# A change to a kernel

A Trainium2 kernel in raw Bass. Each change is traced through the code before it is run; then its result is given, and at the end why.

## The inputs

The reference program's inputs, by name, type and shape:

~~~text
x: float32 [4, 512, 256]
ctx_1024: float32 [4, 1024, 256]
mask_1x1xSxS2_ik0: int32 [1, 1, 512, 1024]
L0_attn_w_qkv: float32 [256, 3072]
L0_attn_w_o: float32 [1024, 256]
L0_attn_log_p: float32 [16, 1, 1]
L0_attn_log_a: float32 [16, 1, 1]
L0_attn_w1: float32 [32, 32]
L0_attn_b1: float32 [32]
L0_attn_w2: float32 [32, 16]
L0_attn_b2: float32 [16]
L0_xattn_Wq: float32 [256, 256]
L0_xattn_Wk: float32 [256, 256]
L0_xattn_Wv: float32 [256, 256]
L0_xattn_Wo: float32 [256, 256]
L0_xattn_bo: float32 [256]
L0_ffn_Wq: float32 [256, 512]
L0_ffn_Wk: float32 [256, 512]
L0_ffn_Ws: float32 [256, 40]
L0_ffn_Wd: float32 [256, 40]
L0_ffn_Wv: float32 [5, 256, 64]
L0_ffn_Wo: float32 [5, 64, 256]
L1_attn_W_qkv: float32 [768, 256]
L1_attn_W_o: float32 [256, 256]
L1_xattn_w_q: float32 [256, 256]
L1_xattn_b_q: float32 [256]
L1_xattn_w_k: float32 [256, 256]
L1_xattn_b_k: float32 [256]
L1_xattn_w_v: float32 [256, 256]
L1_xattn_b_v: float32 [256]
L1_xattn_w_o: float32 [256, 256]
L1_xattn_b_o: float32 [256]
L1_ffn_gate_w: float32 [32, 256]
L1_ffn_gate_bias: float32 [32]
L1_ffn_w_gate: float32 [32, 128, 256]
L1_ffn_w_up: float32 [32, 128, 256]
L1_ffn_w_down: float32 [32, 256, 128]
L1_ffn_sh_gate: float32 [256, 256]
L1_ffn_sh_up: float32 [256, 256]
L1_ffn_sh_down: float32 [256, 256]
~~~

## The kernel

This version passes the check below. Parts that the changes do not touch are left out, as marked.

~~~python
import itertools
import numpy as np
import concourse.bass as bass
from concourse import mybir
from contextlib import ExitStack
F32 = mybir.dt.float32
BF16 = mybir.dt.bfloat16
I32 = mybir.dt.int32
U32 = mybir.dt.uint32
ALU = mybir.AluOpType
ACT = mybir.ActivationFunctionType
AX = mybir.AxisListType
P = 128
B, S, DM = 4, 512, 256
# ... lines 15 to 20 left out
STAGES = "ABCDEF"
NBARS = len(STAGES) + 1
# ... lines 23 to 28 left out
def rope_pair_tables():
# ... lines 30 to 35 left out
    dims = [d for _, width in HEAD_GROUPS for d in range(HD) for _ in range(width)]
    return cos[dims].astype(np.float32), sin[dims].astype(np.float32)
class Chain:
    def __init__(self, eng, sem):
        self.eng, self.sem, self.n = eng, sem, 0
    def link(self, ins):
        self.n += 1
        ins.then_inc(self.sem, 1)
        self.eng.wait_ge(self.sem, self.n)
def clear_all(eng, sems):
    nums = sorted({s.num for s in sems})
    firsts = [n for n in nums if n - 1 not in nums]
    lasts = [n for n in nums if n + 1 not in nums]
    for a, b in zip(firsts, lasts):
        eng.sem_clear(range(a, b + 1))
class Steps:
    def __init__(self, eng, bars, clears):
        self.eng, self.bars, self.clears, self.k = eng, bars, clears, NBARS - 2
    def end(self):
        k = self.k % NBARS
        self.k += 1
        self.eng.drain().then_inc(self.bars[k], 1)
        self.eng.wait_ge(self.bars[k], 5)
        if self.clears:
            self.eng.sem_clear(self.bars[(k - 1) % NBARS])
    def end_round(self, sems=()):
        if self.clears:
            clear_all(self.eng, sems)
        self.end()
        while self.k % NBARS:
            self.end()
class Attn16:
    def __init__(self, name, nk, causal, masked, rope, cross):
        self.name, self.nk, self.causal, self.masked, self.rope, self.cross = name, nk, causal, masked, rope, cross
        self.nj = nk // P
        self.halves = nk // BANK
        if cross:
            self.tiles = [("k", t, f) for t in range(2) for f in range(self.halves)] + [("q", 0, 0), ("q", 1, 0)]
            self.split_order = [0, 1, 2, 4, 3, 5]
        else:
            self.tiles = [(kind, t, 0) for t in range(2) for kind in "kq"]
            self.split_order = [0, 1, 2, 3]
        self.place = {e: k for k, e in enumerate(self.split_order)}
        self.moves = [(kind, t, gr) for t in range(2) for kind, gr in (("k", 0), ("q", 0), ("k", 1), ("q", 1), ("k", 2), ("q", 2))]
        self.step = 2 if rope else 1
        self.s_banks = [0, 1]
        self.banks_deep = 4 if cross else 6 // self.step
# ... lines 83 to 92 left out
        self.tile_slot = {x[1:]: k for k, x in enumerate(self.slots) if x[0] == "s"}
        self.den_slot = {x[1]: k for k, x in enumerate(self.slots) if x[0] == "den"}
        self.norm_slot = {x[1]: k for k, x in enumerate(self.slots) if x[0] == "norm"}
    def bank(self, e):
        return 2 + e % 4 if self.cross else self.step * e % 6
    def cast_by_act(self, kind):
        return self.cross and (kind == "k" or not self.masked)
# ... lines 100 to 110 left out
    def slot_order(self):
        ns, lead = self.ns, 4
        rate = 2 * ns // self.half
        tiles = [("s", h, e) for h in range(NH) for e in range(ns)]
        order, ends, at = list(tiles[:2 * ns + lead]), [], 2 * ns + lead
        ends.append(len(order))
        for t in range(self.steps + 3):
            g, r = divmod(t - self.half - self.nj - 1, self.nj)
            if 0 <= g < 4 and r == 0:
                order.append(("den", g))
            order += tiles[at:at + rate]
            at += rate
            g, r = divmod(t - self.half - self.nj - 2, self.nj)
            if 0 <= g < 4 and r == 0:
                order.append(("norm", g))
            ends.append(len(order))
        return order, ends
# ... lines 128 to 131 left out
NH = 16
HD = 16
# ... lines 134 to 138 left out
TOKENS = B * S
# ... lines 140 to 145 left out
CB = Attn16("B", CTX, False, False, False, True)
CD = Attn16("D", S, True, False, True, False)
CE = Attn16("E", CTX, False, True, False, True)
CFG = {"B": CB, "D": CD, "E": CE}
QPART = [0, 0, 0, 1, 1, 2]
KPART = [0, 1, 2, 0, 1, 0]
SLOTS, TURNED = 3, 3
STACKED = 16 * (len(QPART) + len(KPART))
HEAD_GROUPS = [(0, 2), (2, 2), (4, 4)]
GROUP_AT = {8 * t + first: 3 * t + gr for t in range(2) for gr, (first, _) in enumerate(HEAD_GROUPS)}
KR = 6 * HD
KST = KR + 3
Y_COLS = 256
def y_tile(ps, stage, i):
    if stage == "C":
        return ps[:, 2 + i, 0:Y_COLS]
    return ps[:, 7 - i // 2, (i % 2) * Y_COLS:(i % 2 + 1) * Y_COLS]
EARLY = {"A": [3, 2, 1], "B": [0, 1], "C": [0, 1, 2], "D": [0, 1], "E": [0, 1]}
def decoder(nc, io, out, rounds=B):
    ctx = ExitStack()
    with ctx:
        def sb(name, shape, dt=F32):
            return ctx.enter_context(nc.sbuf_tensor(name, shape, dt))
        def sem(name):
            s = ctx.enter_context(nc.semaphore(name))
            counting.append(s)
            return s
        counting = []
# ... lines 174 to 209 left out
        gateB = sb("gateB", [P, NE])
        rank5 = sb("rank5", [P, 5])
        NWIN = 632
        biasA = sb("biasA", [P, NWIN])
        kerA = sb("kerA", [P, NWIN])
        w1A = sb("w1A", [P, 2, 64])
        w2A = sb("w2A", [P, 32])
        b1A = sb("b1A", [P, 1])
        cosA = sb("cosA", [P, S])
        sinA = sb("sinA", [P, S])
        WCOLS = 3712
        wbuf = sb("wbuf", [P, 2, WCOLS])
        ps = ctx.enter_context(nc.psum_tensor("ps", [P, 8, BANK], F32))
        bars = [ctx.enter_context(nc.semaphore(f"phase{k}")) for k in range(NBARS)]
        setup_loaded = ctx.enter_context(nc.semaphore("setup_loaded"))
        setup_dve = ctx.enter_context(nc.semaphore("setup_dve"))
        setup_pool_sem = ctx.enter_context(nc.semaphore("setup_pool"))
        setup_pe_sem = ctx.enter_context(nc.semaphore("setup_pe"))
# ... lines 228 to 233 stand in the diff
        outputs_stored = ctx.enter_context(nc.semaphore("outputs_stored"))
        dve_chain = sem("dve_chain")
        pool_chain = sem("pool_chain")
        ln_var = sem("ln_var")
        ln_pow = sem("ln_pow")
        ln_xn = sem("ln_xn")
        ln_tr = sem("ln_tr")
        ln_T = sem("ln_T")
        x_biased = {c: sem(f"x_biased_{c}") for c in "BE"}
        x_kept = sem("x_kept")
        next_var = sem("next_var")
        next_pow = sem("next_pow")
        next_xn = sem("next_xn")
        next_tr = sem("next_tr")
        next_T = sem("next_T")
        w_loaded = {s: sem(f"w_loaded_{s}") for s in "BCDE"}
        sm = {}
        for c in CFG:
            if c in STAGES:
                for n in ("proj", "cast", "val", "split", "v_mm", "v_up", "v_zero", "k_ones", *(f"stack_in{gr}" for gr in GROUP_AT.values()), "slot_mm", "slot_free",
                          "m_parts", "m_mm", "m_row", "st_mm", "exp", "pv", "o_up", "recip", "y_mm"):
                    sm[c, n] = sm["B", n] if c == "D" and "B" in STAGES else sem(f"{n}_{c}")
        def scope(fn):
            with ExitStack() as inner:
                return fn(lambda name, shape, dt=F32: inner.enter_context(nc.sbuf_tensor(name, shape, dt)))
        NVAL = 4
        def attn16_mem(sb2):
            m = {}
            m["QS"] = sb2("QS", [P, NH, S], BF16)
            m["KS"] = sb2("KS", [P, NH, CTX], BF16)
# ... lines 264 to 270 left out
            m.update(scope(lambda sb3: dict(QP=sb3("QP", [P, 3, 2, S], BF16), KP=sb3("KP", [P, 3, 2, CTX], BF16),
# ... lines 272 to 276 left out
            soon = sb2("ON_soon", [P, 2, S])
            m["ON"] = [soon[:, 0, :], soon[:, 1, :], late[:, 0, :], late[:, 1, :]]
            return m
        M16 = scope(attn16_mem)
        xnB = M16["OT"][:, 0:2, :].rearrange("p e (i c) -> p (e i) c", c=DM)
        WIDTH = {"B": 2560, "D": 3584, "E": 2560, "C": 3616}
        ORDER = [s for s in "BCDE" if s in STAGES]
        slot_of = {s: n % 2 for n, s in enumerate(ORDER)}
        def W(stage, first, cols):
            return wbuf[:, slot_of[stage], first:first + cols]
        def ln_stats(ch, rows, var, early=()):
# ... lines 288 to 294 left out
        def ln_scaled(dve, ch, rows, powered, n, done, to=xn):
# ... lines 296 to 302 left out
        def add_residual(stage, i, start):
            nc.tensor.matmul(y_tile(ps, stage, i), ident[:, :], x[:, i, :], start=start, stop=False, skip_group_check=(stage != "C"))
# ... lines 305 to 333 left out
        def keep_warm(count, bank=7, masks=True):
            for _ in range(count):
# ... lines 336 to 339 left out
        def ln_pe(pe, n):
            rows = xnB if STAGES[n] == "A" else xn
            for i in range(NI):
                pe.wait_ge(ln_xn, NI * n + i + 1)
                for k in range(KD):
                    last = nc.tensor.transpose(ps[:, k, i * P:(i + 1) * P], rows[:, i, k * P:(k + 1) * P], ident[:, :])
            last.then_inc(ln_tr, 1)
        def ln_act(act, n):
            act.wait_ge(ln_tr, n + 1)
            for k in range(KD):
                last = nc.scalar.activation(xnT[:, k, :], ps[:, k, :], ACT.Copy)
            last.then_inc(ln_T, 1)
        def a16_sp(sp, c):
            m = M16
            g = lambda n: sm[c.name, n]
            sp.dma_start(m["KS"][KR:KST, :, :].rearrange("p h n -> p (h n)").bitcast(mybir.dt.uint16), io["k_unit"].partition_broadcast(3)).then_inc(g("k_ones"), 16)
            for kind, t, gr in c.moves:
                n = S if kind == "q" else c.nk
                stack, parts, order = (m["QS"], m["QP"], QPART) if kind == "q" else (m["KS"], m["KP"], KPART)
                last = max(k for k, e in enumerate(c.split_order) if c.tiles[e][:2] == (kind, t))
# ... lines 360 to 371 stand in the diff
            src = ctxT if c.cross else xnT
            nw = 4 if c.rope else 2
            wq, wk = 0, (2 if c.rope else 1) * KD * DM
            wv = nw * KD * DM
            wo = wv + KD * DM
            pe.wait_ge(w_loaded[c.name], 16)
            if c.cross:
                pe.wait_ge(ctx_loaded, 16)
            def project(e):
                kind, t, f = c.tiles[e]
                if e >= c.banks_deep:
                    pe.wait_ge(g("val"), e - c.banks_deep + 1)
                if e == 1 and not c.cross:
                    pe.wait_ge(x_kept, n)
                for v in range(c.step):
                    base = (wq if kind == "q" else wk) + v * KD * DM
                    for k in range(KD):
                        rhs = xnT[:, k, :] if kind == "q" else src[:, k, f * BANK:(f + 1) * BANK]
                        last = nc.tensor.matmul(ps[:, c.bank(e) + v, :], W(c.name, base + k * DM + t * P, P), rhs,
                                                start=(k == 0), stop=(k == KD - 1))
                last.then_inc(g("proj"), 1)
            def values(j):
                if j >= 2:
                    pe.wait_ge(g("v_up"), j - 1)
                for e in range(2):
                    jt = 2 * j + e
                    o = ps[:, 6 + j % 2, e * DM:(e + 1) * DM]
                    for k in range(KD):
                        last = nc.tensor.matmul(o, src[:, k, jt * P:(jt + 1) * P],
                                                W(c.name, wv + k * DM, DM), start=(k == 0), stop=(k == KD - 1 and not c.masked))
                    if c.masked:
                        last = nc.tensor.matmul(o, ones[:, :], bvE[0:1, :], start=False, stop=True)
                last.then_inc(g("v_mm"), 1)
            if c.cross:
# ... lines 406 to 411 left out
                    project(e)
                if n:
                    pe.wait_ge(x_kept, n)
                values(0)
            else:
                keep_warm(WARM_LN)
                ln_pe(pe, n)
                keep_warm(WARM_T)
                pe.wait_ge(ln_T, n + 1)
                for e in range(4):
                    project(e)
                values(0)
            for j in range(1, c.nj // 2):
                values(j)
            pe.wait_ge(g("v_up"), c.nj // 2)
            pe.wait_ge(g("val"), len(c.tiles))
            keep_warm(WARM_STACK)
            plain = not (c.causal or c.masked)
# ... lines 430 to 436 stand in the diff
                                        start=True, stop=not c.causal)
                if c.causal:
                    last = nc.tensor.matmul(ps[:, k % SLOTS, i * P:(i + 1) * P], identb[:, :], caus[:, :], start=False, stop=True)
                last.then_inc(g("slot_mm"), 1)
            def den_turned(k):
                gq = c.slots[k][1]
                pe.wait_ge(g("o_up"), 2 * gq + 2)
                for i in range(NI):
                    last = nc.tensor.matmul(ps[:, k % SLOTS, 4 * i:4 * i + 4], m["OT"][:, gq, i * P:(i + 1) * P], selden[:, :].rearrange("p (a b) -> p a b", a=4)[:, :, 0],
                                            start=True, stop=True)
                last.then_inc(g("slot_mm"), 1)
            def inverse_spread(k):
                gq = c.slots[k][1]
                pe.wait_ge(g("recip"), gq + 1)
                for i in range(NI):
                    last = nc.tensor.matmul(ps[:, k % SLOTS, i * P:(i + 1) * P], m["rqs"][:, i, :, :].rearrange("p e d -> p (e d)"), ident[:, :],
                                            start=True, stop=True)
                last.then_inc(g("slot_mm"), 1)
            def fill(first, end):
                for k in range(first, end):
# ... lines 457 to 472 left out
            def scores_t(t, x):
# ... lines 474 to 480 left out
                for e in range(2):
# ... lines 482 to 486 left out
                    last = nc.tensor.matmul(o, m["KS"][0:KST, h, j * P:(j + 1) * P], m["QS"][0:KST, h, q0:S],
# ... lines 488 to 525 left out
            def residual(i):
                if c.name in x_biased:
                    pe.wait_ge(x_biased[c.name], 1)
# ... lines 529 to 552 left out
        def a16_act(act, c, n):
            m = M16
            g = lambda s: sm[c.name, s]
            def val(e):
                kind, t, f = c.tiles[e]
                act.wait_ge(g("proj"), c.place[e] + 1)
                if e >= NVAL:
                    act.wait_ge(g("split"), e - NVAL + 1)
                o = m["val"][:, e % NVAL, :]
                if c.cast_by_act(kind):
                    top = m["QP"][:, 0, t, :] if kind == "q" else m["KP"][:, 0, t, f * BANK:(f + 1) * BANK]
# ... lines 564 to 567 left out
                if c.masked:
                    nc.scalar.activation(o, ps[:, c.bank(e), :], ACT.Identity, bias=(bqE if kind == "q" else bkE)[:, t:t + 1]).then_inc(g("val"), 1)
                else:
                    nc.scalar.activation(o, ps[:, c.bank(e), :], ACT.Copy).then_inc(g("val"), 1)
            def values(j):
                act.wait_ge(g("v_mm"), j + 1)
                nc.scalar.activation(m["VP"][:, 2 * j:2 * j + 2, :, 0:HD],
                                     ps[:, 6 + j % 2, :].rearrange("p (j h d) -> p j h d", j=2, d=HD), ACT.Copy).then_inc(g("v_up"), 1)
            if c.cross:
# ... lines 577 to 579 left out
            if c.cross:
# ... lines 581 to 583 left out
            values(0)
            for j in range(1, c.nj // 2):
                values(j)
            def row(h):
                act.wait_ge(g("m_mm"), h + 1)
                nc.scalar.activation(m["QS"][KR:KST, h, :], ps[KR:KST, 7, :], ACT.Copy).then_inc(g("m_row"), 1)
            def exponent(t, x):
# ... lines 591 to 595 left out
                for e in range(2):
                    n = 2 * k + e
                    act.wait_ge(g("st_mm"), n + 1)
                    nc.scalar.activation(m["PT"][:, mp % 2, j % 2, e, 0:w], ps[:, SLOTS + n % TURNED, 0:w], ACT.Exp,
                                         scale=HD ** -0.5).then_inc(g("exp"), 1)
            def gather(t):
                for mp, j in c.pairs_at(t):
                    if j == c.nj - 1:
                        act.wait_ge(g("pv"), t + 1)
                        r = 64 * (mp % 2)
                        nc.scalar.activation(m["OT"][r:r + 64, mp // 2, :], ps[r:r + 64, 6, :], ACT.Copy).then_inc(g("o_up"), 1)
            for h in c.rows_after(0):
                row(h)
            for t in range(c.steps):
                exponent(t, 0)
                if t:
                    for h in c.rows_after(t):
                        row(h)
                if len(c.pairs_at(t)) == 2:
                    exponent(t, 1)
                if t:
                    gather(t - 1)
            gather(c.steps - 1)
        def a16_dve(dve, ch, c):
            m = M16
            g = lambda s: sm[c.name, s]
            def parts(dst, src, rest, last_sem, cast=False):
                if not cast:
                    ch.link(nc.vector.tensor_copy(dst(0), src))
                ch.link(nc.vector.tensor_tensor(rest, src, dst(0), ALU.subtract))
                ch.link(nc.vector.tensor_copy(dst(1), rest))
                nc.vector.tensor_tensor(dst(2), rest, dst(1), ALU.subtract).then_inc(last_sem, 1)
            for k, e in enumerate(c.split_order):
                kind, t, f = c.tiles[e]
                if c.rope:
                    dve.wait_ge(g("proj"), e + 1)
                    b0 = c.bank(e)
                    if e >= 1:
                        dve.wait_ge(g("split"), e)
                    ch.link(nc.vector.tensor_tensor(m["rope"][:, :], ps[:, b0 + 1, :], sinD[:, :], ALU.mult))
                    ch.link(nc.vector.tensor_tensor(m["val"][:, e % NVAL, :], ps[:, b0, :], cosD[:, :], ALU.mult))
                    nc.vector.tensor_tensor(m["val"][:, e % NVAL, :], m["val"][:, e % NVAL, :], m["rope"][:, :], ALU.add).then_inc(g("val"), 1)
                dve.wait_ge(g("val"), k + 1)
                if c.masked and kind == "q":
                    ch.link(nc.vector.tensor_tensor(m["val"][:, e % NVAL, :], m["val"][:, e % NVAL, :], live[:, :], ALU.mult))
                if k >= 1:
                    dve.wait_ge(g("split"), k)
                dst = (lambda a: m["QP"][:, a, t, :]) if kind == "q" else (lambda a: m["KP"][:, a, t, f * BANK:(f + 1) * BANK])
                if c.cast_by_act(kind):
                    dve.wait_ge(g("cast"), sum(c.cast_by_act(c.tiles[o][0]) for o in c.split_order[:k + 1]))
                parts(dst, m["val"][:, e % NVAL, :], m["rest"][:, :], g("split"), c.cast_by_act(kind))
            def maximum(k):
                _, h, e = c.slots[k]
# ... lines 649 to 655 left out
            def negated(h):
# ... lines 657 to 659 left out
                nm = m["nm"][:, :] if c.halves == 2 else m["mx"][:, h % 2, :, 0]
                if h >= 2:
                    dve.wait_ge(g("m_mm"), h - 1)
                parts(lambda a: m["nmp"][:, h % 2, :, a], nm, m["nr"][:, :], g("m_parts"))
                dve.wait_ge(g("m_parts"), h + 1)
            for k, slot in enumerate(c.slots):
                dve.wait_ge(g("slot_mm"), k + 1)
                if slot[0] == "s":
                    maximum(k)
                    if slot[2] == c.ns - 1:
                        negated(slot[1])
                elif slot[0] == "den":
                    nc.vector.reciprocal(m["rq"][:, :, :], ps[:, k % SLOTS, 0:4 * NI].rearrange("p (i e) -> p i e", i=NI)).then_inc(g("slot_free"), 1)
                    dve.wait_ge(g("slot_free"), k + 1)
                    if slot[1]:
                        dve.wait_ge(g("slot_mm"), c.norm_slot[slot[1] - 1] + 1)
                    nc.vector.tensor_copy(m["rqs"][:, :, :, :], spread(m["rq"][:, :, :], 3, [P, NI, 4, 32])).then_inc(g("recip"), 1)
                else:
# ... lines 678 to 684 stand in the diff
                    nc.vector.tensor_tensor(x[:, :, :], x[:, :, :], spread(bo[:, :], 1, [P, NI, DM]), ALU.add).then_inc(x_biased[c.name], 1)
            dve.wait_ge(g("y_mm"), 2)
            for i in EARLY[c.name]:
                last = nc.vector.bn_stats(out=st6[:, i, :], in_=y_tile(ps, c.name, i))
            ch.link(last)
            dve.wait_ge(g("y_mm"), NI)
        EXTRA = {}
        SETUP_MORE = {}
        def named(prefix, *names):
            if prefix in STAGES:
                for n in names:
                    sm[prefix, n] = sem(f"{n}_{prefix}")
        def spread(ap, axis, shape):
            return ap.unsqueeze(axis).broadcast_to(shape)
        def top_mask(ch, v, groups, n, keep, c1, c2, mask):
            shape = [P, groups, n, n]
            other, own = spread(v, 2, shape), spread(v, 3, shape)
            earlier = spread(tri[:, 0:n, 0:n], 1, shape)
# ... lines 703 to 757 left out
        C_BACK = {s + 1: q for s, q in C_WEIGH.items()}
        def c_pe(pe, _, n, st):
            m = MC
            g = lambda s: sm["C", s]
            pe.wait_ge(w_loaded["C"], 16)
# ... lines 763 to 841 left out
            def expert_turn(i):
# ... lines 843 to 845 left out
                for t, rows in enumerate(KT_AE):
                    last = nc.tensor.transpose(ps[0:rows, i % 2, t * P:(t + 1) * P], m["ae2"][:, i, t * P:t * P + rows], ident[:, :])
                last.then_inc(g("aet_mm"), 1)
            def expert_out(i):
                pe.wait_ge(g("aet_up"), i + 1)
                for t, rows in enumerate(KT_AE):
# ... lines 852 to 863 left out
        def c_act(act, _, n, st):
# ... lines 865 to 871 left out
            for x, e in enumerate(C_TILES):
# ... lines 873 to 894 left out
            for i in range(NI):
                act.wait_ge(g("aet_mm"), i + 1)
                for t, rows in enumerate(KT_AE):
                    last = nc.scalar.activation(m["aeT"][0:rows, t, i * P:(i + 1) * P], ps[0:rows, i % 2, t * P:(t + 1) * P], ACT.Copy)
                last.then_inc(g("aet_up"), 1)
        def mix(ch, part, i, done):
# ... lines 901 to 912 left out
            ch.eng.wait_ge(sm["C", "v_up"], done)
# ... lines 914 to 922 left out
                    ch.link(nc.gpsimd.tensor_tensor(t, m["at"][:, q % 2, :, :].rearrange("p i (h k) -> p i h k", h=2), pick, ALU.mult))
# ... lines 924 to 961 left out
                return nc.vector.tensor_tensor(m["at"][:, q % 2, i, :].rearrange("p (h k) -> p h k", h=2),
                                               ps[:, 6 + q % 2, i * P:(i + 1) * P].rearrange("p (h k) -> p h k", h=2),
                                               spread(m["rden"][:, i, 2 * q:2 * q + 2], 2, [P, 2, CW]), ALU.mult)
# ... lines 965 to 1019 left out
        slot_rows = nc.dram_tensor("slot_rows", (NE * ROOM + P, ROW), F32, kind="Internal").ap()
        sums = [nc.dram_tensor(f"sums{r}", (ROOM, DM), F32, kind="Internal").ap() for r in range(NACC)]
        padded, zeroed, experts_in = setup_loaded, setup_act, setup_dve
# ... lines 1023 to 1089 left out
        def f_pe(pe, last_round):
            m = MF
            g = lambda s: sm["F", s]
            pe.wait_ge(ln_T, STAGES.index("F"))
# ... lines 1094 to 1114 left out
            pe.wait_ge(x_kept, STAGES.index("E"))
# ... lines 1116 to 1137 left out
        def gate_choice(dve, ch, m, beside=lambda e: None):
# ... lines 1139 to 1169 left out
        def gate_slots(dve, ch, m, bank, read=()):
# ... lines 1171 to 1198 left out
        ranks_read = kt_ready
# ... lines 1200 to 1205 left out
        NT = B * NI
# ... lines 1207 to 1224 left out
        moe_signals = ("tables", "late_in", *(f"x_in{r}" for r in range(RX)), "xt_mm", "xt_up", "gu_mm", "silu", "hid", "ht_mm", "ht_up", "y_mm", "y_up",
                       *(f"added{r}" for r in range(NACC)), *(f"sums_in{q}" for q in range(B)), "summed")
        sm.update({("G", signal): s for signal, s in zip(moe_signals, [s for (stage, _), s in list(sm.items()) if stage in "CE"])})
# ... lines 1228 to 1232 left out
        def load_experts(sp, group):
            for e in group:
                sp.dma_start(MG["W"][:, e, :], io["wF"][NSH + e]).then_inc(sm["G", "late_in"] if e in LATE else experts_in, 16)
        def zero_sums(sp):
            sp.dma_start(sums[0][TOKENS:ROOM, :], io["nil"][TOKENS:ROOM, :]).then_inc(zeroed, 16)
            for r in range(1, NACC):
                sp.dma_start(sums[r], io["nil"]).then_inc(zeroed, 16)
        def pad_experts(sp):
            sp.dma_start(slot_rows[NE * ROOM:NE * ROOM + P, :], io["padrows"][0:P, :]).then_inc(padded, 16)
            for e in range(NE):
                end = sp.value_load(ends[0:1, e:e + 1], min_val=ROOM * e, max_val=ROOM * e + TOKENS - S)
                sp.dma_start(slot_rows[bass.ds(end, GROWN), :], io["padrows"]).then_inc(padded, 16)
        def g_sp(sp):
# ... lines 1246 to 1248 left out
            sp.wait_ge(padded, 16 * (NE + 1))
# ... lines 1250 to 1252 left out
            for b in range(NBLOCK):
                if b == NFULL:
                    sp.wait_ge(scattered, 16 * B * NI * TOPK)
# ... lines 1256 to 1261 left out
            for q in range(B):
                for r in range(NACC):
                    sp.dma_start(m["sum"][:, r, NI * q:NI * (q + 1), :], sums[r][S * q:S * (q + 1), :].rearrange("(t p) d -> p t d", p=P)).then_inc(g(f"sums_in{q}"), 16)
            for q in range(B):
                sp.wait_ge(g("summed"), q + 1)
                sp.dma_start(out[q].rearrange("(t p) d -> p t d", p=P), m["sum"][:, 0, NI * q:NI * (q + 1), :]).then_inc(outputs_stored, 16)
            sp.wait_ge(outputs_stored, 16 * B)
        def g_pool(pool):
# ... lines 1270 to 1273 left out
            pool.wait_ge(zeroed, 16 * NACC)
# ... lines 1275 to 1280 left out
        def g_pe(pe):
# ... lines 1282 to 1313 left out
            pe.wait_ge(experts_in, 16 * (NE - len(LATE)))
# ... lines 1315 to 1349 left out
        def g_dve(dve):
# ... lines 1351 to 1376 left out
            for n, step in enumerate((1, 2, 4, 8, 16, 32)):
# ... lines 1378 to 1405 left out
            for q in range(B):
                tiles = slice(NI * q, NI * (q + 1))
                dve.wait_ge(g(f"sums_in{q}"), 16 * NACC)
                nc.vector.tensor_tensor(m["sum"][:, 2, tiles, :], m["sum"][:, 2, tiles, :], m["sum"][:, 3, tiles, :], ALU.add)
                ch.link(nc.vector.tensor_tensor(m["sum"][:, 0, tiles, :], m["sum"][:, 0, tiles, :], m["sum"][:, 1, tiles, :], ALU.add))
                nc.vector.tensor_tensor(m["sum"][:, 0, tiles, :], m["sum"][:, 0, tiles, :], m["sum"][:, 2, tiles, :], ALU.add).then_inc(g("summed"), 1)
        AH, AW = 16, 64
        AQ, AU = 16, 8
        A_TI = list(range(NI))[::-1]
        SA_R = [4, 2, 1, 1]
        CH_R = [8, 4, 4, 4]
        CHUNKS = [(i, r) for i in A_TI for r in range(0, AQ, CH_R[i])]
# ... lines 1418 to 1422 left out
        sk = [nc.dram_tensor(f"scores{i}", (AU * AH, AQ * (i + 1) * P), F32, kind="Internal").ap() for i in range(NI)]
# ... lines 1424 to 1447 left out
        SMALL = min(n for n, (i, _) in enumerate(CHUNKS) if i < 2)
# ... lines 1449 to 1458 left out
        A_UNITS = [(n, q) for n, (i, _) in enumerate(CHUNKS) for q in range(0, CH_R[i], 2 * SA_R[i])]
# ... lines 1460 to 1462 left out
        A_TURNS = [[(q, j) for q in range(0, CH_R[i], 4) for j in range(i + 1)] for i, _ in CHUNKS]
        ROWS_TO = [sum(CH_R[i] for i, _ in CHUNKS[:n]) for n in range(NCHUNK + 1)]
        TILE_END = {i: max(n for n in range(NCHUNK) if CHUNKS[n][0] == i) for i in range(NI)}
        HALVES = [2 if FIRST[c] != LAST[c] else 1 for c, _ in A_UNITS]
        HIDDEN_TO = [sum(HALVES[:k]) for k in range(NU + 1)]
        V_HEADS = [4, 2, 1, 1]
        VALUES_AT = [[0, 0], [0, 0, 1, 1], [0, 0, 1, 1, 2, 2, 3, 3], [0, 1, 2, 3, 4, 4, 5, 5]]
        def turn_banks():
            after = [[] for _ in range(NU + 4)]
            for c in range(NCHUNK):
                units = range(FIRST[c + 2], FIRST[c + 3])
                n = len(A_TURNS[c])
                for k in range(n):
                    after[units[k * len(units) // n]].append(("turn", c, k))
                i = CHUNKS[c][0]
                if TILE_END[i] == c:
                    at = [units[-1] + 1 + d for d in VALUES_AT[i]]
                    for v, u in enumerate(at):
                        after[u].append(("values", i, v))
                    after[at[-1] + 1].append(("out", i, 0))
            order = [u for us in after for u in us]
            return order, [sum(len(us) for us in after[:n]) for n in range(NU + 5)]
        DOWN_FIRST = [FIRST[c + 1] - 1 for c in range(NCHUNK - 1) if FIRST[c + 1] == LAST[c + 1]]
# ... lines 1486 to 1492 stand in the diff
            g = lambda s: sm["A", s]
            if b == 0:
                load_later(sp)
            load_weights(sp, ORDER[0])
            def store(hq, k):
                i = A_TI[k]
                L = (i + 1) * P
                sp.wait_ge(g("s_up"), NI * hq + k + 1)
                rows = sk[i].rearrange("(u h) (q j) -> h q u j", u=AU, q=AQ)
                for hh in range(4):
                    sp.dma_start(rows[4 * hq + hh], M2["Ss"][i][:, hh * L:(hh + 1) * L]).then_inc(g(f"out{i}"), 16)
            def stored(i):
                sp.wait_ge(g(f"out{i}"), 16 * AH)
            def load(c):
                i, r, R, L = chunk(c)
                if c == 0:
                    sp.dma_start(fin(c)[:, 0:R * L // 2], sk[i][:, r * L:r * L + R * L // 2]).then_inc(g(loaded(c)), 16)
                    sp.dma_start(fin(c)[:, R * L // 2:R * L], sk[i][:, r * L + R * L // 2:(r + R) * L]).then_inc(g("fin_half"), 16)
# ... lines 1511 to 1537 left out
            sp.wait_ge(g("bank_mm"), BANK_OF["values", 2, len(VALUES_AT[2]) - 1] + 1)
            load_ctx(sp, b)
        def a_pe(pe, gated):
# ... lines 1541 to 1543 left out
            def project(e):
# ... lines 1545 to 1547 left out
                kind, hf = divmod(r, 2)
                col = kind * HW + (2 * grp + hf) * P
# ... lines 1550 to 1553 left out
            def values(e):
                if e < 4:
                    pe.wait_ge(g("rope"), 7 + e // 2)
                else:
                    pe.wait_ge(g("v_up"), e - 3)
                i, f = divmod(e, 2)
                for k in range(KD):
                    last = nc.tensor.matmul(ps[:, 4 + e % 4, :], xnTA[:, k, i * P:(i + 1) * P],
                                            m["w"][:, k, 2 * HW + f * BANK:2 * HW + (f + 1) * BANK], start=(k == 0), stop=(k == KD - 1))
                last.then_inc(g("v_mm"), 1)
# ... lines 1564 to 1576 left out
            def up(k):
                c, q0 = A_UNITS[k]
                i, r, _, L = chunk(c)
                R = SA_R[i]
# ... lines 1581 to 1584 left out
                def scored(e, b):
                    rows = slice(32 * e, 32 * e + 32)
                    first = (q0 + b * R) * L
                    nc.tensor.matmul(ps[64 * b:64 * b + 64, A_UP + e, 0:R * L], w1A[rows, 0, :], fin(c)[rows, first:first + R * L],
# ... lines 1589 to 1594 left out
                tiles = list(itertools.product(range(4), range(2)))
                if k == FIRST[c]:
                    if k:
                        pe.wait_ge(g("gelu"), HIDDEN_TO[k])
                    for e, b in tiles:
                        scored(e, b)
                    for q in range(R):
                        for e, b in tiles:
                            last = distant(e, b, q)
                    last.then_inc(g("w1"), HALVES[k])
                else:
                    pe.wait_ge(g("gelu"), HIDDEN_TO[k] - 1)
                    for e, b in tiles[:4]:
                        scored(e, b)
                    pe.wait_ge(g("gelu"), HIDDEN_TO[k])
                    for (e, b), (e2, b2) in zip(tiles[:4], tiles[4:]):
# ... lines 1611 to 1613 left out
                    for e, b in tiles[4:]:
                        last = distant(e, b, 0)
                    last.then_inc(g("w1"), 1)
            def down(k):
                c, _ = A_UNITS[k]
                i, _, _, L = chunk(c)
# ... lines 1620 to 1629 left out
            def turn(y, c, k):
                _, _, _, L = chunk(c)
# ... lines 1632 to 1646 left out
            def out_product(y, i):
                pe.wait_ge(g("bank_up"), BANK_OF["values", i, len(VALUES_AT[i]) - 1] + 1)
# ... lines 1649 to 1659 left out
            for hq in range(NI):
                for k in range(NI):
# ... lines 1662 to 1664 left out
                    else:
                        values(NI * (hq - 2) + k)
# ... lines 1667 to 1677 left out
            for k in range(NU + 4):
# ... lines 1679 to 1689 left out
                for y in range(BANKS_TO[k], BANKS_TO[k + 1]):
# ... lines 1691 to 1697 left out
                    elif what == "values":
# ... lines 1699 to 1701 left out
        def a_act(act, gated):
# ... lines 1703 to 1706 left out
            for hq in range(NI):
                for k in range(NI):
                    i = A_TI[k]
                    L = (i + 1) * P
# ... lines 1711 to 1721 left out
            def weights(c):
                _, _, R, L = chunk(c)
# ... lines 1724 to 1728 left out
            for k in range(NU):
                c, _ = A_UNITS[k]
                i, _, _, L = chunk(c)
# ... lines 1732 to 1742 left out
        def a_dve(dve, ch, gated):
# ... lines 1744 to 1767 left out
            def refined(k):
                c, q0 = A_UNITS[k]
                i, r, _, L = chunk(c)
                R, slot = SA_R[i], c % 4
                dve.wait_ge(g("w2"), k + 1)
                for b in range(2):
                    first = q0 + b * R
                    rows = fin(c)[:, first * L:(first + R) * L]
# ... lines 1776 to 1786 left out
            def normal(c):
                _, _, R, L = chunk(c)
# ... lines 1789 to 1795 left out
            for k in range(NU + 4):
# ... lines 1797 to 1802 left out
                for y in range(BANKS_TO[k], BANKS_TO[k + 1]):
# ... lines 1804 to 1806 left out
                    if what == "turn":
                        q, j = A_TURNS[a][b]
                        first = CHUNKS[a][1] + q
                        nc.vector.tensor_copy(m["PT"][CHUNKS[a][0], j][:, first:first + 4, :], bank.rearrange("p (q c) -> p q c", q=4)).then_inc(g("bank_up"), 1)
                    elif what == "values":
# ... lines 1812 to 1831 left out
        def more_pool(pool):
            nc.gpsimd.memset(tri[:, :, :], 1.0).then_inc(setup_pool_sem, 1)
            pool.wait_ge(setup_pool_sem, 9)
            nc.gpsimd.affine_select(out=tri[:, :, :], in_=tri[:, :, :], compare_op=ALU.is_ge, fill=0.0,
                                    base=-1, pattern=[[1, 8], [-1, 8]], channel_multiplier=0).then_inc(setup_pool_sem, 1)
            nc.gpsimd.memset(half[:, :], -0.5).then_inc(setup_pool_sem, 1)
            pool.wait_ge(setup_pool_sem, 11)
# ... lines 1839 to 1858 left out
        later_in, mask_in, maskT_in = setup_pe_sem, kt_dve, setup_pool_sem
# ... lines 1860 to 1901 left out
        def setup_pool(pool):
            for t in (ident, selden, SU["cf"][:, 0, :], SU["cf"][:, 1, :]):
                nc.gpsimd.memset(t[:, :] if t is ident or t is selden else t, 0.0).then_inc(setup_pool_sem, 1)
            pool.wait_ge(setup_pool_sem, 4)
            nc.gpsimd.affine_select(out=ident[:, :], in_=ident[:, :], compare_op=ALU.not_equal, fill=1.0,
                                    base=0, pattern=[[-1, P]], channel_multiplier=1).then_inc(setup_pool_sem, 1)
            sv = selden[:, :].rearrange("p (a b) -> p a b", a=4)
            nc.gpsimd.affine_select(out=sv, in_=sv, compare_op=ALU.not_equal, fill=1.0,
                                    base=-HD, pattern=[[-32, 4], [0, 32]], channel_multiplier=1).then_inc(setup_pool_sem, 1)
            nc.gpsimd.affine_select(out=SU["cf"][:, 0, :], in_=SU["cf"][:, 0, :], compare_op=ALU.is_ge, fill=NEG,
                                    base=0, pattern=[[-1, P]], channel_multiplier=1).then_inc(setup_pool_sem, 1)
            nc.gpsimd.affine_select(out=SU["cf"][:, 1, :], in_=SU["cf"][:, 1, :], compare_op=ALU.is_ge, fill=NEG,
                                    base=0, pattern=[[1, P]], channel_multiplier=-1).then_inc(setup_pool_sem, 1)
            SETUP_MORE["pool"](pool)
        def setup_vector(dve):
# ... lines 1917 to 1919 left out
            def link(ins):
                n[0] += 1
                ins.then_inc(kt_dve, 1)
                dve.wait_ge(kt_dve, n[0])
# ... lines 1924 to 1927 left out
            dve.wait_ge(setup_pool_sem, 8)
# ... lines 1929 to 1937 left out
            dve.wait_ge(kt_act, 2)
# ... lines 1939 to 1941 left out
            dve.wait_ge(kt_act, 3)
            nc.vector.tensor_scalar(m["kt"][:, :], m["kt"][:, :], m["e"][:, 0:1], None, ALU.mult).then_inc(kt_ready, 1)
# ... lines 1944 to 1948 left out
            dve.wait_ge(kt_ready, 1)
            nc.vector.scalar_tensor_tensor(out=biasA[:, :], in0=m["kt"][:, :], scalar=m["b2"][:, 0:1], in1=m["ahead"][:, :],
                                           op0=ALU.add, op1=ALU.add)
        def setup_pe(pe):
            pe.wait_ge(setup_pool_sem, 11)
            for k in range(KD):
                next_pe(pe, k, k)
        def setup_scalar(act):
            m = MK
            setup_act_queue(act)
            act.wait_ge(kt_dve, 2)
            nc.scalar.activation(m["la"][:, :], m["e"][:, :], ACT.Exp).then_inc(kt_act, 1)
            act.wait_ge(kt_act, 1)
            nc.scalar.activation(m["la"][:, :], m["la"][:, :], ACT.Ln, bias=1.0).then_inc(kt_act, 1)
            for k in range(KD):
                next_act(act, k, k)
            act.wait_ge(kt_dve, 4)
            nc.scalar.activation(m["kt"][:, :], m["dist"][:, :], ACT.Ln, bias=1.0, scale=m["r"][:, 1:2]).then_inc(kt_act, 1)
        block = ctx.enter_context(nc.Block())
        def load_weights(sp, s):
            sp.dma_start(W(s, 0, WIDTH[s]), io["w" + s]).then_inc(w_loaded[s], 16)
        @block.sync
        def _(sp):
# ... lines 1972 to 1979 stand in the diff
                clear_all(sp, [x_stored, *GATE_SIGNALS])
            def other_stages(b, last):
                for s in STAGES[1:]:
                    if s in CFG:
                        a16_sp(sp, CFG[s])
                    elif s == "F":
                        f_sp(sp, b, last)
                        clear_all(sp, done_by_now)
                    else:
                        EXTRA[s]["sp"](sp, b, STAGES.index(s), st)
                    if s in ORDER and ORDER.index(s) + 1 < len(ORDER):
                        load_weights(sp, ORDER[ORDER.index(s) + 1])
                    if last and s == "C":
                        zero_sums(sp)
                    if last and s == "E":
# ... lines 1995 to 2001 stand in the diff
            for b in range(rounds):
                other_stages(b, b == rounds - 1)
                if b < rounds - 1:
                    first_stage(b + 1)
            g_sp(sp)
        @block.gpsimd
        def _(pool):
            st = Steps(pool, bars, False)
            setup_pool(pool)
            st.end()
            st.end_round()
            st.end()
            for b in range(rounds):
                ch = Chain(pool, pool_chain)
                for n, s in enumerate(STAGES[1:]):
                    ln_pool(pool, n)
                    if s in CFG:
                        a16_pool(pool, ch, CFG[s])
                        if s == "B" and b:
                            for k in range(NI * TOPK):
                                pool.wait_ge(sm["B", "exp"], EXP_FIRST + EXP_STEP * k)
# ... lines 2023 to 2029 left out
                st.end_round()
# ... lines 2031 to 2034 left out
        def _(act):
# ... lines 2036 to 2038 left out
            st.end_round()
            a_act(act, False)
            st.end()
            for b in range(rounds):
                for n, s in enumerate(STAGES[1:]):
                    if s in CFG:
                        a16_act(act, CFG[s], n)
# ... lines 2046 to 2048 left out
                            f_act(act, b == rounds - 1)
                        else:
                            EXTRA[s]["act"](act, None, n, st)
                    st.end()
                st.end_round()
                if b < rounds - 1:
                    a_act(act, True)
                    st.end()
            g_act(act)
        @block.vector
        def _(dve):
            st = Steps(dve, bars, False)
            setup_vector(dve)
            st.end()
            st.end_round()
            ch = Chain(dve, dve_chain)
            a_dve(dve, ch, False)
            st.end()
            for b in range(rounds):
                for n, s in enumerate(STAGES[1:]):
                    ln_dve(dve, ch, n, STAGES[n])
                    if s in CFG:
                        a16_dve(dve, ch, CFG[s])
                    elif s == "F":
                        f_dve(dve, ch, b == rounds - 1)
                    else:
                        EXTRA[s]["dve"](dve, ch, n, st)
                    st.end()
                st.end_round()
                if b < rounds - 1:
                    ch = Chain(dve, dve_chain)
                    a_dve(dve, ch, True)
                    st.end()
            g_dve(dve)
        @block.tensor
        def _(pe):
            st = Steps(pe, bars, False)
            setup_pe(pe)
            st.end()
            st.end_round()
            a_pe(pe, False)
            st.end()
            for b in range(rounds):
                for n, s in enumerate(STAGES[1:]):
                    if s in CFG:
                        a16_pe(pe, CFG[s], n)
                    else:
                        keep_warm(WARM_LN, bank=5)
                        ln_pe(pe, n)
                        keep_warm(WARM_T, bank=5)
                        if s == "F":
                            f_pe(pe, b == rounds - 1)
                        else:
                            EXTRA[s]["pe"](pe, None, n, st)
                    st.end()
                st.end_round()
                if b < rounds - 1:
                    a_pe(pe, True)
                    st.end()
            g_pe(pe)
def lay_out_more(d, a, ktiles):
    import numpy as np
    wo = a["L0_ffn_Wo"].reshape(320, DM)
    wop = np.zeros((3 * P, DM), wo.dtype)
    wop[:320] = wo
    d["wC"] = np.concatenate([ktiles(w) for w in (a["L0_ffn_Wq"], a["L0_ffn_Wk"],
                                                  np.concatenate([a["L0_ffn_Ws"], a["L0_ffn_Wd"]], 1),
# ... lines 2116 to 2126 left out
    perm = np.array([(8 * t + first + h) * HD + f for t in range(2) for first, width in HEAD_GROUPS for f in range(HD) for h in range(width)])
    for stage, blocks in (("wB", 4), ("wD", 8), ("wE", 4)):
        w = d[stage]
        d[stage] = np.concatenate([w[:, :blocks * DM].reshape(P, blocks, DM)[:, :, perm].reshape(P, -1), w[:, blocks * DM:]], 1)
# ... lines 2131 to 2159 left out
def lay_out(i):
# ... lines 2161 to 2164 left out
    def padded_out(w):
        q = np.zeros((NH, 32, w.shape[1]), w.dtype)
        q[:, :HD, :] = w.reshape(NH, HD, -1)
        return ktiles(q.reshape(NH * 32, -1))
    a = {k: np.asarray(v) for k, v in i.items()}
# ... lines 2170 to 2186 left out
    return {n: np.ascontiguousarray(v) for n, v in d.items()}
def kernel(**inputs):
# ... lines 2189 to 2193 left out
    for name, a in lay_out(inputs).items():
        arrays[f"in_{name}"] = a
        io[name] = nc.dram_tensor(f"in_{name}", a.shape, _mybir.dt.from_np(a.dtype), kind="ExternalInput").ap()
    out = nc.dram_tensor("out_0", (B, S, DM), _mybir.dt.float32, kind="ExternalOutput").ap()
    decoder(nc, io, out, B)
    r = _run(nc, [arrays], core_ids=[0])
    return r.results[0]["out_0"]
~~~

## The check

Each version is built for the chip and then run in the instruction-level simulator with its race detector on. The run must end, and the outputs must be finite and agree with the reference within bounds. A version can fail by a data race, a semaphore race, a deadlock, NaN or inf, wrong values, a read of memory that it has not written, or a refusal by the build. The simulator fills memory that was never written with NaN and refuses most reads of bytes that still belong to an earlier tile.

## Change 1, to the kernel above

~~~diff
--- before.py
+++ after.py
@@ -228,6 +228,7 @@
         setup_act = ctx.enter_context(nc.semaphore("setup_act"))
         ctx_loaded = sem("ctx_loaded")
         x_stored = ctx.enter_context(nc.semaphore("x_stored"))
+        kt_act = ctx.enter_context(nc.semaphore("kt_act"))
         kt_dve = ctx.enter_context(nc.semaphore("kt_dve"))
         kt_ready = ctx.enter_context(nc.semaphore("kt_ready"))
         scattered = ctx.enter_context(nc.semaphore("scattered"))
@@ -360,12 +361,33 @@
                 sp.wait_ge(g("split"), last + 1)
                 first, width = HEAD_GROUPS[gr]
                 for r, a in enumerate(order):
+                    if c.cross and (t, gr) == (0, 0) and r >= HALF_MOVE:
+                        continue
                     sp.dma_start(stack[HD * r:HD * (r + 1), 8 * t + first:8 * t + first + width, 0:n],
                                  parts[HD * first:HD * (first + width), a, t, 0:n]).then_inc(g(f"stack_in{3 * t + gr}"), 16)
+        HALF_MOVE = 3
+        moved_soon = kt_act
+        def wait_stacked(eng, c, group):
+            soon = 16 * (len(QPART) + len(KPART) - 2 * HALF_MOVE) if c.cross and group == GROUP_AT[0] else 0
+            eng.wait_ge(sm[c.name, f"stack_in{group}"], STACKED - soon)
+            if soon:
+                eng.wait_ge(moved_soon, soon)
+        def first_moves_pool(pool, c):
+            m = M16
+            first, width = HEAD_GROUPS[0]
+            for kind in "kq":
+                n = S if kind == "q" else c.nk
+                stack, parts, order = (m["QS"], m["QP"], QPART) if kind == "q" else (m["KS"], m["KP"], KPART)
+                pool.wait_ge(sm[c.name, "split"], max(c.place[e] for e in range(len(c.tiles)) if c.tiles[e][:2] == (kind, 0)) + 1)
+                for r, a in list(enumerate(order))[HALF_MOVE:]:
+                    nc.gpsimd.dma_start(stack[HD * r:HD * (r + 1), first:first + width, 0:n],
+                                        parts[HD * first:HD * (first + width), a, 0, 0:n]).then_inc(moved_soon, 16)
         def a16_pool(pool, ch, c):
             vp = M16["VP"][:, 0:c.nj, :, :].rearrange("p j h d -> p (j h) d")
             ch.link(nc.gpsimd.memset(vp[:, :, HD:32], 0.0))
             nc.gpsimd.memset(vp[:, :, HD:HD + 1], 1.0).then_inc(sm[c.name, "v_zero"], 1)
+            if c.cross:
+                first_moves_pool(pool, c)
         def a16_pe(pe, c, n):
             m = M16
             g = lambda s: sm[c.name, s]
@@ -430,7 +452,7 @@
             def scores(k):
                 _, h, e = c.slots[k]
                 if h in GROUP_AT and e == 0:
-                    pe.wait_ge(g(f"stack_in{GROUP_AT[h]}"), STACKED)
+                    wait_stacked(pe, c, GROUP_AT[h])
                 i, f, w = c.s_tiles[e]
                 o = ps[:, k % SLOTS, 0:w]
                 last = nc.tensor.matmul(o, m["QS"][0:KR, h, i * P:(i + 1) * P], m["KS"][0:KR, h, f:f + w],
@@ -678,7 +700,7 @@
                     gq = slot[1]
                     if gq == 2:
                         for gr in GROUP_AT.values():
-                            dve.wait_ge(g(f"stack_in{gr}"), STACKED)
+                            wait_stacked(dve, c, gr)
                     nc.vector.tensor_tensor(m["ON"][gq], m["OT"][:, gq, :], ps[:, k % SLOTS, :], ALU.mult).then_inc(g("slot_free"), 1)
                 if c.name in x_biased and k == c.tile_slot[NH - 1, c.ns - 1]:
                     bo = boB if c.name == "B" else boE
@@ -1486,7 +1508,6 @@
         EXP_GAPS = [LAST[c] + 1 for c in range(1, SMALL)]
         A_BANKS, BANKS_TO = turn_banks()
         BANK_OF = {u: k for k, u in enumerate(A_BANKS)}
-        kt_act = ctx.enter_context(nc.semaphore("kt_act"))
         def load_ctx(sp, b):
             sp.dma_start(ctxT[:, :, :], io["ctxT"][bass.ds(b, 1), :, :].rearrange("o (k p) j -> p (o k) j", p=P)).then_inc(ctx_loaded, 16)
         def a_sp(sp, b):
@@ -1972,8 +1993,8 @@
             st = Steps(sp, bars, True)
             setup_sp(sp)
             st.end()
-            st.end_round(counting + [padded, zeroed, experts_in, kt_ready, kt_dve, setup_pool_sem])
-            done_by_now = [ctx_loaded, *x_biased.values(), *w_loaded.values(), *(a for (stage, _), a in sm.items() if stage != STAGES[-1])]
+            st.end_round(counting + [padded, zeroed, experts_in, kt_ready, kt_dve, kt_act, setup_pool_sem])
+            done_by_now = [ctx_loaded, moved_soon, *x_biased.values(), *w_loaded.values(), *(a for (stage, _), a in sm.items() if stage != STAGES[-1])]
             def first_stage(b):
                 a_sp(sp, b)
                 st.end()
@@ -1995,7 +2016,7 @@
                         pad_experts(sp)
                     st.end()
                     if s == "B":
-                        clear_all(sp, [sem_b for (stage, _), sem_b in sm.items() if stage == "B"])
+                        clear_all(sp, [sem_b for (stage, _), sem_b in sm.items() if stage == "B"] + [moved_soon])
                 st.end_round([s for s in counting if s not in done_by_now])
                 sp.dma_start(x_rows(b), x[:, :, :]).then_inc(x_stored, 16)
             first_stage(0)
~~~

### Trace

1. The diff in order.
- `kt_act` is allocated beside `kt_dve` instead of after `turn_banks`; semaphore numbers shift.
- `a16_sp` skips moves with `r >= HALF_MOVE` for `(t, gr) == (0, 0)` in cross stages.
- New names: `HALF_MOVE = 3`, `moved_soon = kt_act`, `wait_stacked`, `first_moves_pool`.
- `a16_pool` calls `first_moves_pool` in cross stages, after its memsets.
- `scores` on PE and the `gq == 2` branch on DVE use `wait_stacked`.
- `kt_act` joins the clear after setup, `moved_soon` joins `done_by_now` and the clear after B.

2. Names. `moved_soon = kt_act` executes after the new allocation line, so it is bound. `a16_sp` reads `HALF_MOVE` only when the sync block calls it, after the assignment. `sm` and `GROUP_AT` exist. The removed allocation leaves no visible use without a binding. `clear_all` builds ranges only from the exact sorted numbers given, so a renumbering cannot pull in a foreign semaphore.

3. Are all twelve moves of group 0 made exactly once? `QPART` and `KPART` have six entries each, `STACKED = 16 * 12 = 192`. SP keeps r = 0, 1, 2 for k and for q: 6 moves, `stack_in0` ends at 96. Pool makes r = 3, 4, 5 for each: 6 moves, `moved_soon` ends at 96. `soon = 16 * (12 - 6) = 96`, so the waits are 192 - 96 = 96 and 96. Both are the full totals, so a partial count of several DMAs in flight cannot satisfy them; this is the hazard that the Trainium skill's DMA page describes for shared semaphores, and only the full sum is used here. For groups 1 to 5, and for D, `soon = 0` and 192 stands.

4. Do the bytes match? Pool at r = 3 writes `stack[48:64, 0:2, 0:n]` from `parts[0:32, a, 0, 0:n]`, with a = `QPART[3]` = 1 or `KPART[3]` = 0. The SP line with t = 0, first = 0, width = 2 gives the same expression. At r = 5 rows are 80 to 95. Rows from `KR = 96` on belong to `k_ones` and `row(h)`, so they do not meet. The operands are bf16 on both sides, with no cast or transpose, which the skill's DMA page allows from GpSimd. Source runs are n elements on 32 partitions, so there are few descriptors.

5. Are the sources written before Pool issues? For cross, k halves 0 and 1 of t = 0 are e = 0, 1, at places 0, 1, so Pool waits `split` >= 2. The q tile t = 0 is e = 4, since four k tiles precede the q tiles; `place[4]` = 3, so `split` >= 4. DVE increments `split` once per tile in `split_order`: trips 0, 1, 2, then e = 4 on trip 3. A later trip first waits `split` >= k, so increments come in order. In each trip `dst(1)` is linked before the last subtraction, and `dst(0)` is either linked or cast by ACT behind `dve.wait_ge(g("cast"), ...)`. The increment rides on the `dst(2)` write. Parts 0, 1 and 2 are therefore complete.

6. Who reads the moved rows? PE reads `QS[0:KR, h]` and `KS[0:KR, h]` in `scores`. At h = 0, e = 0 it now waits both counts. Head 1 follows in PE order; head 2 takes group 1, unchanged. `scores_t` has unprinted lines, but transposed scores for heads 0 and 1 depend on the row maxima from these same scores, and the slot order opens with ("s", 0, 0). The printed order covers them.

7. Who overwrites QP and KP while Pool DMAs may still be reading? `ON[2]` and `ON[3]` use `late`, whose definition is left out; the branch at `gq == 2` waits every group, and its group 0 wait now includes `moved_soon` >= 96. A completed DMA has also finished its reads. The wait precedes the first late write, as before. `ON[0]` and `ON[1]` live in `ON_soon`.

8. Could Pool's new block on `split` starve someone? `v_zero` is incremented before the new call. Split 4 needs projections, casts and `ln_T`; `ln_pool(pool, n)` stands before `a16_pool`. Were `x_kept` raised by something after it, PE waits for it only after its projections in a cross stage, so `split` 4 would still arrive. Scatter work in B with b > 0 sits behind `exp`, which is later than `split` anyway. Lines 2023 to 2029 are left out. No printed cycle appears.

9. Is the semaphore life sound? In setup ACT raises `kt_act` to 3 and DVE waits 2 and 3. Then `st.end()` gathers all five engines, SP clears in `end_round`, and a further barrier follows. B starts from 0 and reaches 96. PE and DVE wait for 96 before B's `st.end()`, so no increment is outstanding when SP clears after it.

10. Second use: C and D do not touch it (`c.cross` is false in D). SP's clear after B precedes SP's arrival at C's barrier, so Pool's first increment in E is ordered after it. E ends at 96 with both waits done before its barrier; the F clear of `done_by_now` follows, and F's own barrier orders it before the next round's B. `st.end_round` removes only `counting` entries, where `kt_act` is not. Can a stale 96 pass a wait early in E or in round 1? Both are preceded by a clear, so no.

11. Do two engines' DMAs mix on one semaphore? `stack_in0` is raised by SP alone and `moved_soon` by Pool alone after setup. Clearing before reuse also meets the skill's rule that a DMA semaphore is 0 at first use.

12. Forecast. The riskiest new access is Pool's read of QP and KP against the late `ON` writes, closed by `wait_stacked(dve, c, gr)`; the next is the reuse of `kt_act`, closed by the three clears between barriers. Remaining doubt lies in unprinted lines that could wait for the old 192 on group 0. The printed lines point to a pass.

Verdict before the run: it passes the check (chance of passing: 85 in 100).

### Result

The version failed with a semaphore race.

~~~text
SemaphoreRace: Pool (I-4699) drains, which waits for semaphore $114 kt_act to reach 192, the software DGE's count for the DMAs it queued on it, but the semaphore is at 96 after being decremented or cleared without a dma_reset: on hardware Pool is still waiting (dma_reset the semaphore before clearing it).
~~~

## Trying a fix

Pool's drain waits until `kt_act` ($114) holds the software DGE's count of what was queued on it. `first_moves_pool` queues six DMAs of 16 per cross stage: 96 in B, 192 in all after E of the first round. The `+ [moved_soon]` that the change adds to SP's clear after B takes the semaphore back to 0 but leaves the DGE count, so E ends at 96 and the drain in `Steps.end` never sees 192. `moved_soon` in `done_by_now` repeats the slip in F. A DGE reset at each clear or no clear after the first DMA would be a repair. The printed code shows no reset, so a running total serves: PE and DVE wait for 96 times the cross stages so far. The setup clear precedes every such DMA and stays.

~~~diff
--- before.py
+++ after.py
@@ -368,9 +368,9 @@
         HALF_MOVE = 3
         moved_soon = kt_act
-        def wait_stacked(eng, c, group):
+        def wait_stacked(eng, c, group, cross_uses):
             soon = 16 * (len(QPART) + len(KPART) - 2 * HALF_MOVE) if c.cross and group == GROUP_AT[0] else 0
             eng.wait_ge(sm[c.name, f"stack_in{group}"], STACKED - soon)
             if soon:
-                eng.wait_ge(moved_soon, soon)
+                eng.wait_ge(moved_soon, soon * cross_uses)
         def first_moves_pool(pool, c):
             m = M16
@@ -389,5 +389,5 @@
             if c.cross:
                 first_moves_pool(pool, c)
-        def a16_pe(pe, c, n):
+        def a16_pe(pe, c, n, cross_uses):
             m = M16
             g = lambda s: sm[c.name, s]
@@ -453,5 +453,5 @@
                 _, h, e = c.slots[k]
                 if h in GROUP_AT and e == 0:
-                    wait_stacked(pe, c, GROUP_AT[h])
+                    wait_stacked(pe, c, GROUP_AT[h], cross_uses)
                 i, f, w = c.s_tiles[e]
                 o = ps[:, k % SLOTS, 0:w]
@@ -639,5 +639,5 @@
                     gather(t - 1)
             gather(c.steps - 1)
-        def a16_dve(dve, ch, c):
+        def a16_dve(dve, ch, c, cross_uses):
             m = M16
             g = lambda s: sm[c.name, s]
@@ -701,5 +701,5 @@
                     if gq == 2:
                         for gr in GROUP_AT.values():
-                            wait_stacked(dve, c, gr)
+                            wait_stacked(dve, c, gr, cross_uses)
                     nc.vector.tensor_tensor(m["ON"][gq], m["OT"][:, gq, :], ps[:, k % SLOTS, :], ALU.mult).then_inc(g("slot_free"), 1)
                 if c.name in x_biased and k == c.tile_slot[NH - 1, c.ns - 1]:
@@ -1995,5 +1995,5 @@
             st.end()
             st.end_round(counting + [padded, zeroed, experts_in, kt_ready, kt_dve, kt_act, setup_pool_sem])
-            done_by_now = [ctx_loaded, moved_soon, *x_biased.values(), *w_loaded.values(), *(a for (stage, _), a in sm.items() if stage != STAGES[-1])]
+            done_by_now = [ctx_loaded, *x_biased.values(), *w_loaded.values(), *(a for (stage, _), a in sm.items() if stage != STAGES[-1])]
             def first_stage(b):
                 a_sp(sp, b)
@@ -2017,5 +2017,5 @@
                     st.end()
                     if s == "B":
-                        clear_all(sp, [sem_b for (stage, _), sem_b in sm.items() if stage == "B"] + [moved_soon])
+                        clear_all(sp, [sem_b for (stage, _), sem_b in sm.items() if stage == "B"])
                 st.end_round([s for s in counting if s not in done_by_now])
                 sp.dma_start(x_rows(b), x[:, :, :]).then_inc(x_stored, 16)
@@ -2090,5 +2090,5 @@
                     ln_dve(dve, ch, n, STAGES[n])
                     if s in CFG:
-                        a16_dve(dve, ch, CFG[s])
+                        a16_dve(dve, ch, CFG[s], 2 * b + 1 + (s == "E"))
                     elif s == "F":
                         f_dve(dve, ch, b == rounds - 1)
@@ -2113,5 +2113,5 @@
                 for n, s in enumerate(STAGES[1:]):
                     if s in CFG:
-                        a16_pe(pe, CFG[s], n)
+                        a16_pe(pe, CFG[s], n, 2 * b + 1 + (s == "E"))
                     else:
                         keep_warm(WARM_LN, bank=5)
~~~

The semaphore and the DGE count now rise together: 96 after B, 192 after E, 768 after four rounds, so each Pool drain finds its total. Waits for 96 * (2b + 1) in B and 96 * (2b + 2) in E count all moves so far, and the next stage's moves come after a barrier. The new risk is a wrong multiplier. Later rounds were not reached by the failed run and could hide another fault, likely only in left-out lines. Chance of passing: 86 in 100.

The patched version passed the check.

The pass bears out that, once the clears after B and in F are gone, a running total satisfies Pool's drains through all rounds and the waits scaled by `cross_uses` keep the order. The reported fault is removed; the version was not run on a chip. Nothing of the change is given up: Pool still makes six of the twelve moves, and no wait is added. That the clear in F alone would fail was not tested.

## Why change 1 failed

The rule comes from the message: Pool's drain waits for the software DGE's own count of the DMAs queued on a semaphore, and a clear without `dma_reset` does not lower that count. Before the change `kt_act` carried, in the printed lines, only ACT's setup increments, and SP made every move of group 0, so no Pool DMA was counted on either semaphore. By the message, Pool on hardware would still be waiting (not run).

The trace in hindsight. Steps 10 and 11 went wrong. The counts and orders in step 9 hold, but it judged the semaphore's life from the semaphore's value alone. Step 10 counted that value correctly and asked only whether a stale 96 could pass a wait. Step 11 closed with "Clearing before reuse also meets the skill's rule that a DMA semaphore is 0 at first use"; a rule about the first DMA use does not license a clear between uses. Step 12 repeated this by naming the clears as what closes the reuse.

The printed code showed the meeting place: `nc.gpsimd.dma_start` with `.then_inc(moved_soon, 16)`, two clears of that semaphore by SP after Pool's DMAs, and `self.eng.drain()` in `Steps.end`, which Pool too runs (its `st.end_round()` in each round is printed; its call at the end of each stage is likely in left-out lines). No step examined that drain. `stack_in0`, cleared beside it, is raised by SP's DMAs, so it was no precedent for the software DGE. The wait `16 * B * NI * TOPK` on `scattered` shows a total over all rounds in use.

To carry over. When a change puts Pool-issued DMAs on a semaphore that is cleared between uses, set the running total of queued increments beside the semaphore's value at each later Pool drain. A clear without `dma_reset` parts the two.
